# Per-pair buffers for the split and transposed input rows, with the input-row pipeline on the Tensor, Scalar and Vector engines moved earlier

A Trainium2 kernel in raw Bass, reviewed for correctness before it was run.

## The reference

~~~python
import numpy as np
import jax
import jax.numpy as jnp
def _softmax(x, axis=-1):
    return jax.nn.softmax(x, axis=axis)
def _gelu(x):
    return jax.nn.gelu(x, approximate=True)
def _silu(x):
    return jax.nn.silu(x)
def _sigmoid(x):
    return jax.nn.sigmoid(x)
def _layernorm(x, axis=-1, eps=1e-05):
    m = jnp.mean(x, axis=axis, keepdims=True)
    v = jnp.var(x, axis=axis, keepdims=True)
    return (x - m) / jnp.sqrt(v + eps)
def _scatter_add(tgt, idx, src, axis=0):
    return tgt.at[idx].add(src)
def _segment_sum(src, seg, n):
    return jax.ops.segment_sum(src, seg, n)
kernel_name = 'mk_rec_standalone_d1_rec_r8_748985'
def setup_inputs(seed: int=0):
    np.random.seed(seed)
    _w = jnp.asarray
    def _rec_inputs():
        import jax
        import jax.numpy as jnp
        _rk = jax.random.key(seed)
        r_movie_id = jax.random.randint(jax.random.fold_in(_rk, 1), (2048, 1), 145, 999883, jnp.int32)
        r_target_movie_id = jax.random.randint(jax.random.fold_in(_rk, 2), (2048, 1), 238, 999973, jnp.int32)
        return (r_movie_id, r_target_movie_id)
    r_movie_id, r_target_movie_id = _rec_inputs()
    def _L0_rec_setup():
        import jax, jax.numpy as jnp
        import numpy as np
        VOCAB = 125000
        EMBED = 64
        BATCH = 1024
        NUM_SAMPLED = 1024
        NEG_INF = -1000000000.0
        def _log_uniform_expected_count(ids, num_sampled, range_max):
            idsf = ids.astype(jnp.float32)
            p = (jnp.log(idsf + 2.0) - jnp.log(idsf + 1.0)) / jnp.log(float(range_max) + 1.0)
            return -jnp.expm1(num_sampled * jnp.log1p(-p))
        key = jax.random.key(seed)
        k1, k2, k3, k4, k5, k6 = jax.random.split(key, 6)
        movie_id = jax.random.randint(k1, (BATCH, 1), 0, VOCAB, dtype=jnp.int32)
        target_movie_id = jax.random.randint(k2, (BATCH, 1), 0, VOCAB, dtype=jnp.int32)
        sampled_ids = jax.random.randint(k3, (NUM_SAMPLED,), 0, VOCAB, dtype=jnp.int32)
        front_emb = jax.random.normal(k4, (VOCAB, EMBED), dtype=jnp.float32) * 0.05
        after_emb = jax.random.normal(k5, (VOCAB, EMBED), dtype=jnp.float32) * 0.05
        after_bias = jax.random.normal(k6, (VOCAB,), dtype=jnp.float32) * 0.05
        return {'movie_id': movie_id, 'target_movie_id': target_movie_id, 'sampled_ids': sampled_ids, 'front_emb': front_emb, 'after_emb': after_emb, 'after_bias': after_bias}
    _L0_rec_all = _L0_rec_setup()
    _L0_rec_in = {k: v for k, v in _L0_rec_all.items() if k in ('sampled_ids', 'front_emb', 'after_emb', 'after_bias')}
    del _L0_rec_all
    return {'r_movie_id': r_movie_id, 'r_target_movie_id': r_target_movie_id, 'L0_rec_sampled_ids': _L0_rec_in['sampled_ids'], 'L0_rec_front_emb': _L0_rec_in['front_emb'], 'L0_rec_after_emb': _L0_rec_in['after_emb'], 'L0_rec_after_bias': _L0_rec_in['after_bias']}
def reference(r_movie_id, r_target_movie_id, L0_rec_sampled_ids, L0_rec_front_emb, L0_rec_after_emb, L0_rec_after_bias):
    import jax
    import jax.numpy as jnp
    def _L0_rec_ref(movie_id, target_movie_id, sampled_ids, front_emb, after_emb, after_bias):
        import jax, jax.numpy as jnp
        import numpy as np
        VOCAB = 125000
        EMBED = 64
        BATCH = 1024
        NUM_SAMPLED = 1024
        NEG_INF = -1000000000.0
        def _log_uniform_expected_count(ids, num_sampled, range_max):
            idsf = ids.astype(jnp.float32)
            p = (jnp.log(idsf + 2.0) - jnp.log(idsf + 1.0)) / jnp.log(float(range_max) + 1.0)
            return -jnp.expm1(num_sampled * jnp.log1p(-p))
        inputs = front_emb[movie_id[:, 0]]
        labels = target_movie_id[:, 0]
        true_w = after_emb[labels]
        true_b = after_bias[labels]
        samp_w = after_emb[sampled_ids]
        samp_b = after_bias[sampled_ids]
        true_logits = jnp.sum(inputs * true_w, axis=-1) + true_b
        sampled_logits = jnp.einsum('bd,sd->bs', inputs, samp_w) + samp_b
        true_logits = true_logits - jnp.log(_log_uniform_expected_count(labels, NUM_SAMPLED, VOCAB))
        sampled_logits = sampled_logits - jnp.log(_log_uniform_expected_count(sampled_ids, NUM_SAMPLED, VOCAB))[None, :]
        hits = sampled_ids[None, :] == labels[:, None]
        sampled_logits = jnp.where(hits, sampled_logits + NEG_INF, sampled_logits)
        logits = jnp.concatenate([true_logits[:, None], sampled_logits], axis=1)
        loss = jax.nn.logsumexp(logits, axis=1) - logits[:, 0]
        return loss
    y = _L0_rec_ref(r_movie_id, r_target_movie_id, L0_rec_sampled_ids, L0_rec_front_emb, L0_rec_after_emb, L0_rec_after_bias)
    return y
_drawn_inputs = setup_inputs
def setup_inputs(seed=0):
    import zlib
    import numpy as np
    out = dict(_drawn_inputs(seed))
    spreads = {}
    factors = {'L0_rec_front_emb': 8.0, 'L0_rec_after_emb': 8.0, 'L0_rec_after_bias': 7.005}
    for name, (base, spread) in spreads.items():
        noise = np.random.default_rng([zlib.crc32(name.encode()), seed]).standard_normal(out[name].shape)
        drawn = base * np.exp(spread * noise) if base else spread * noise
        out[name] = jnp.asarray(drawn.astype(out[name].dtype))
    for name, factor in factors.items():
        out[name] = (out[name] * factor).astype(out[name].dtype)
    return out
~~~

## The kernel before

This version passed the check below.

~~~python
import math
import numpy as np
import concourse.bass as bass
from concourse import mybir
from concourse.alu_op_type import AluOpType as ALU
from contextlib import ExitStack
P = 128
VOCAB = 125000
EMBED = 64
AUG = EMBED + 1
SAMPLES = 1024
BATCH = 2048
SAMPLE_TILES = SAMPLES // P
TILES = BATCH // P
NEG_INF = -1e9
SLOTS = 3
PAIR = 2
WARM_UP = 6
QUARTERS = 4
GROUP = 4
BANK = 512
CORR = SAMPLE_TILES + TILES
SQRT_HALF = 0.70710677
LOG_P = (0.070376836, -0.1151461, 0.116769984)
LOG_Q = (-0.12420141, 0.14249323, -0.16668057)
LOG_R = (0.20000714, -0.24999994, 0.3333333)
LN2_LOW, LN2_HIGH = -0.00021219444, 0.6933594
def log_uniform_loss(nc, ids, sample_row, front, after, out):
    f32, i32 = mybir.dt.float32, mybir.dt.int32
    ACT = mybir.ActivationFunctionType
    AX = mybir.AxisListType
    ctx = ExitStack()
    with ctx:
        def sb(name, shape, dt=f32):
            return ctx.enter_context(nc.sbuf_tensor(name, shape, dt))
        def sem(name):
            return ctx.enter_context(nc.semaphore(name))
        LAB = SAMPLE_TILES
        MOV = SAMPLE_TILES + TILES
        COLS = MOV + TILES
        id_cols = sb("id_cols", [P, COLS], i32)
        wrap = sb("wrap", [P, COLS])
        wrapped = sb("wrapped", [P, COLS])
        rows = sb("rows", [P, COLS], i32)
        label = sb("label", [P, TILES])
        neg_label = sb("neg_label", [P, TILES])
        sample_ids = sb("sample_ids", [P, SAMPLES], i32)
        ident = sb("ident", [P, P])
        big = sb("big", [P, 1])
        ln_big = sb("ln_big", [P, 1])
        w_rows = sb("w_rows", [P, SAMPLE_TILES, AUG])
        x_rows = sb("x_rows", [P, TILES, AUG])
        t_rows = sb("t_rows", [P, TILES, AUG])
        f32r = mybir.dt.float32r
        w_high = sb("w_high", [P, SAMPLE_TILES, 2, EMBED], f32r)
        w_low = sb("w_low", [P, SAMPLE_TILES, 2, EMBED], f32r)
        wT_high = sb("wT_high", [P, SAMPLES], f32r)
        wT_low = sb("wT_low", [P, SAMPLES], f32r)
        x_split = sb("x_split", [P, 2, PAIR, 2, EMBED], f32r)
        xT = sb("xT", [P, 2, PAIR * P], f32r)
        b_cols = sb("b_cols", [P, SAMPLE_TILES])
        b_split = sb("b_split", [P, SAMPLE_TILES, 2], f32r)
        b_parts = sb("b_parts", [P, SAMPLES], f32r)
        ones = sb("ones", [P, P], f32r)
        masks = sb("masks", [P, TILES, SAMPLES])
        prod = sb("prod", [P, TILES, AUG])
        x12 = sb("x12", [P, 2 * CORR])
        expo = sb("expo", [P, 2 * CORR], i32)
        mant_i = sb("mant_i", [P, 2 * CORR], i32)
        small = sb("small", [P, 2 * CORR])
        expf = sb("expf", [P, 2 * CORR])
        mk = sb("mk", [P, 2 * CORR])
        r = sb("r", [P, 2 * CORR])
        r2 = sb("r2", [P, 2 * CORR])
        r3 = sb("r3", [P, 2 * CORR])
        pa = sb("pa", [P, 2 * CORR])
        pq = sb("pq", [P, 2 * CORR])
        pr = sb("pr", [P, 2 * CORR])
        half = sb("half", [P, 2 * CORR])
        logs = sb("logs", [P, 2 * CORR])
        diff = sb("diff", [P, CORR])
        tt = sb("tt", [P, CORR])
        ser = sb("ser", [P, CORR])
        et = sb("et", [P, CORR])
        quot = sb("quot", [P, CORR])
        sel = sb("sel", [P, CORR], i32)
        neg_id = sb("neg_id", [P, CORR])
        log_count = sb("log_count", [P, CORR])
        row_max = sb("row_max", [P, 2, TILES])
        sums = sb("sums", [P, TILES])
        dots = sb("dots", [P, TILES])
        top = sb("top", [P, TILES])
        shifted = sb("shifted", [P, 2, TILES])
        weights = sb("weights", [P, 2, TILES])
        total = sb("total", [P, TILES])
        log_total = sb("log_total", [P, TILES])
        loss = sb("loss", [P, TILES])
        psum = ctx.enter_context(nc.psum_tensor("psum", [P, 8, BANK], f32))
        def logits(t):
            return psum[:, 2 * (t % SLOTS):2 * (t % SLOTS) + 2, :].rearrange("p a n -> p (a n)")
        def x_bank(u):
            return 2 * SLOTS + u % 2
        ids_in = sem("ids_in")
        row_in = sem("row_in")
        rows_ok = sem("rows_ok")
        consts_ok = sem("consts_ok")
        ident_step = sem("ident_step")
        ident_ok = sem("ident_ok")
        labels_ok = sem("labels_ok")
        w_in = [sem(f"w_in{q}") for q in range(QUARTERS)]
        x_in = [sem(f"x_in{k}") for k in range(2)]
        t_in = [sem(f"t_in{k}") for k in range(GROUP)]
        step = sem("step")
        t_ready = sem("t_ready")
        et_ok = sem("et_ok")
        quot_ok = sem("quot_ok")
        log_count_ok = sem("log_count_ok")
        w_high_ok = sem("w_high_ok")
        w_low_ok = sem("w_low_ok")
        w_turned = sem("w_turned")
        wT_high_ok = sem("wT_high_ok")
        wT_low_ok = sem("wT_low_ok")
        b_split_ok = sem("b_split_ok")
        b_turned = sem("b_turned")
        b_parts_ok = sem("b_parts_ok")
        x_high_ok = sem("x_high_ok")
        x_low_ok = sem("x_low_ok")
        x_turned = sem("x_turned")
        xT_ok = sem("xT_ok")
        logits_ok = sem("logits_ok")
        act_mask = sem("act_mask")
        act_square = sem("act_square")
        dve_mask = sem("dve_mask")
        max_ok = sem("max_ok")
        exp_ok = sem("exp_ok")
        dot_ok = sem("dot_ok")
        shifted_ok = sem("shifted_ok")
        weights_ok = sem("weights_ok")
        total_ok = sem("total_ok")
        log_ok = sem("log_ok")
        loss_ok = sem("loss_ok")
        out_ok = sem("out_ok")
        on_act = lambda t: t in (0, 2, 4, 6, 8, 11, 14)
        act_masks = [t for t in range(TILES) if on_act(t)]
        dve_masks = [t for t in range(TILES) if not on_act(t)]
        block = ctx.enter_context(nc.Block())
        @block.sync
        def _(sp):
            sp.dma_start(id_cols[:, :], ids).then_inc(ids_in, 16)
            sp.dma_start(sample_ids[:, :], sample_row.rearrange("(a n) -> a n", a=1).to_broadcast([P, SAMPLES])).then_inc(row_in, 16)
            sp.wait_ge(loss_ok, 1)
            sp.dma_start(out.rearrange("(p t) -> p t", t=TILES), loss[:, :]).then_inc(out_ok, 16)
            sp.wait_ge(out_ok, 16)
        @block.gpsimd
        def _(pool):
            pool.memset(ident[:, :], 0.0).then_inc(ident_step, 1)
            pool.memset(x_rows[:, :, EMBED], 1.0).then_inc(consts_ok, 1)
            pool.memset(ones[:, :].bitcast(f32), 1.0).then_inc(consts_ok, 1)
            pool.memset(b_parts[:, :].bitcast(f32), 0.0).then_inc(consts_ok, 1)
            pool.wait_ge(ident_step, 1)
            pool.affine_select(out=ident[:, :], in_=ident[:, :], compare_op=ALU.not_equal, fill=1.0,
                               base=0, pattern=[[-1, P]], channel_multiplier=1).then_inc(ident_ok, 1)
            def gather(dst, table, col):
                return pool.indirect_dma_start(dst, None, table,
                                               bass.IndirectOffsetOnAxis(ap=rows[:, col:col + 1], axis=0))
            def x_pair(u):
                if u >= 2:
                    pool.wait_ge(x_in[u % 2], 32 * (u // 2))
                for t in (2 * u, 2 * u + 1):
                    gather(x_rows[:, t, 0:EMBED], front, MOV + t).then_inc(x_in[u % 2], 16)
            def true_row(t):
                g, k = divmod(t, GROUP)
                if g:
                    pool.wait_ge(t_in[k], 16 * g)
                gather(t_rows[:, t, :], after, LAB + t).then_inc(t_in[k], 16)
            pool.wait_ge(rows_ok, 1)
            x_pair(0)
            for j in range(SAMPLE_TILES):
                gather(w_rows[:, j, :], after, j).then_inc(w_in[j // 2], 16)
            for u in range(1, TILES // 2):
                x_pair(u)
            for t in range(TILES):
                true_row(t)
        @block.tensor
        def _(pe):
            pe.wait_ge(ident_ok, 1)
            pe.wait_ge(consts_ok, 3)
            def turn_x(u):
                pe.wait_ge(x_low_ok, u + 1)
                if u >= 2:
                    pe.wait_ge(xT_ok, u - 1)
                for i in range(PAIR):
                    m = nc.tensor.transpose(psum[:, x_bank(u), i * P:(i + 1) * P],
                                            x_split[:, u % 2, i].rearrange("p a d -> p (a d)").bitcast(f32), ident[:, :])
                m.then_inc(x_turned, 1)
            def turn_w(q):
                pe.wait_ge(w_low_ok, q + 1)
                for part, src in enumerate((w_high, w_low)):
                    for i in range(2):
                        m = nc.tensor.transpose(psum[:, 2 * q + part, i * P:(i + 1) * P],
                                                src[:, 2 * q + i].rearrange("p a d -> p (a d)").bitcast(f32), ident[:, :])
                m.then_inc(w_turned, 1)
            def turn_b(q):
                pe.wait_ge(b_split_ok, 1 if q < 3 else 2)
                pe.wait_ge(wT_high_ok, q + 1)
                for i in range(2):
                    m = nc.tensor.transpose(psum[0:2, 2 * q, (2 + i) * P:(3 + i) * P],
                                            b_split[:, 2 * q + i, :].bitcast(f32), ident[:, :])
                m.then_inc(b_turned, 1)
            turn_x(0)
            for _ in range(8):
                nc.tensor.matmul(psum[:, 5, :], ones[:, :], b_parts[:, 0:BANK], start=True, stop=True)
            for q in range(QUARTERS - 1):
                turn_w(q)
            pe.wait_ge(xT_ok, 1)
            for q in range(QUARTERS - 1):
                turn_b(q)
            turn_w(3)
            pe.wait_ge(wT_low_ok, 1)
            for _ in range(2):
                nc.tensor.matmul(psum[:, 1, :], wT_high[:, 0:P], wT_high[:, 0:BANK], start=True, stop=True)
            turn_b(3)
            for _ in range(2):
                nc.tensor.matmul(psum[:, 1, :], wT_high[:, 0:P], wT_high[:, 0:BANK], start=True, stop=True)
            def score(t):
                if t >= SLOTS:
                    pe.wait_ge(exp_ok, t - SLOTS + 1)
                for h in range(2):
                    part = slice(h * BANK, (h + 1) * BANK)
                    o = psum[:, 2 * (t % SLOTS) + h, :]
                    x = xT[:, t // 2 % 2, t % 2 * P:(t % 2 + 1) * P]
                    nc.tensor.matmul(o, x, wT_high[:, part], start=True, stop=False)
                    nc.tensor.matmul(o, x, wT_low[:, part], start=False, stop=False)
                    m = nc.tensor.matmul(o, ones[:, :], b_parts[:, part], start=False, stop=True)
                m.then_inc(logits_ok, 1)
            pe.wait_ge(wT_high_ok, QUARTERS)
            pe.wait_ge(wT_low_ok, QUARTERS)
            pe.wait_ge(b_parts_ok, QUARTERS)
            for u in range(TILES // 2):
                pe.wait_ge(xT_ok, u + 1)
                if u + 1 < TILES // 2:
                    turn_x(u + 1)
                score(2 * u)
                score(2 * u + 1)
        @block.scalar
        def _(act):
            nc.scalar.preload_act_table_set("natural_log_exp_and_others")
            made = [0]
            def square(t):
                nc.scalar.activation(masks[:, t, :], sample_ids[:, :], ACT.Square,
                                     bias=neg_label[:, t:t + 1], scale=1.0).then_inc(act_square, 1)
            def hit(t):
                made[0] += 1
                act.wait_ge(act_square, made[0])
                nc.scalar.activation(masks[:, t, :], masks[:, t, :], ACT.Exp, bias=ln_big[:, 0:1],
                                     scale=-256.0).then_inc(act_mask, 1)
            act.wait_ge(row_in, 16)
            act.wait_ge(labels_ok, 1)
            def raise_w(q):
                act.wait_ge(w_in[q], 32)
                j = slice(2 * q, 2 * q + 2)
                nc.scalar.copy(w_high[:, j], w_rows[:, j, 0:EMBED].rearrange("p j (a d) -> p j a d", a=1)
                               .to_broadcast([P, 2, 2, EMBED])).then_inc(w_high_ok, 1)
            def copy_w(q):
                act.wait_ge(w_turned, q + 1)
                c = slice(2 * q * P, (2 * q + 2) * P)
                nc.scalar.copy(wT_high[:, c], psum[:, 2 * q, 0:2 * P]).then_inc(wT_high_ok, 1)
            def copy_b(q):
                act.wait_ge(b_turned, q + 1)
                c = slice(2 * q * P, (2 * q + 2) * P)
                nc.scalar.copy(b_parts[0:2, c], psum[0:2, 2 * q, 2 * P:4 * P]).then_inc(b_parts_ok, 1)
            def raise_x(u):
                act.wait_ge(x_in[u % 2], 32 * (u // 2 + 1))
                if u >= 2:
                    act.wait_ge(x_turned, u - 1)
                nc.scalar.mul(x_split[:, u % 2, :, 0, :], x_rows[:, 2 * u:2 * u + 2, 0:EMBED], -1.0).then_inc(x_high_ok, 1)
            def copy_x(u):
                act.wait_ge(x_turned, u + 1)
                if u >= 2:
                    act.wait_ge(logits_ok, 2 * u - 2)
                nc.scalar.copy(xT[:, u % 2, :], psum[:, x_bank(u), 0:PAIR * P]).then_inc(xT_ok, 1)
            square(0)
            hit(0)
            raise_x(0)
            square(2)
            hit(2)
            raise_w(0)
            copy_x(0)
            square(4)
            act.wait_ge(t_ready, 1)
            nc.scalar.activation(et[:, :], tt[:, :], ACT.Exp, scale=-1.0).then_inc(et_ok, 1)
            raise_w(1)
            act.wait_ge(quot_ok, 1)
            nc.scalar.activation(log_count[:, :], quot[:, :], ACT.Ln).then_inc(log_count_ok, 1)
            hit(4)
            raise_w(2)
            copy_w(0)
            copy_w(1)
            copy_w(2)
            raise_w(3)
            act.wait_ge(consts_ok, 3)
            copy_b(0)
            copy_b(1)
            copy_b(2)
            copy_w(3)
            copy_b(3)
            raise_x(1)
            square(6)
            hit(6)
            todo = {0: 8, 2: 11, 4: 14}
            def exps(t):
                act.wait_ge(max_ok, t + 1)
                nc.scalar.activation(logits(t), logits(t), ACT.Exp, bias=row_max[:, 0, t:t + 1], scale=-1.0,
                                     accum_out=sums[:, t:t + 1]).then_inc(exp_ok, 1)
            for u in range(TILES // 2):
                if u + 1 < TILES // 2:
                    copy_x(u + 1)
                if u + 2 < TILES // 2:
                    raise_x(u + 2)
                exps(2 * u)
                if u in todo:
                    square(todo[u])
                exps(2 * u + 1)
                if u in todo:
                    hit(todo[u])
            act.wait_ge(shifted_ok, 1)
            nc.scalar.activation(weights[:, :, :], shifted[:, :, :], ACT.Exp).then_inc(weights_ok, 1)
            act.wait_ge(total_ok, 1)
            nc.scalar.activation(log_total[:, :], total[:, :], ACT.Ln).then_inc(log_ok, 1)
        @block.vector
        def _(dve):
            done = [0]
            V = nc.vector
            def link(ins):
                done[0] += 1
                ins.then_inc(step, 1)
                dve.wait_ge(step, done[0])
            todo = list(dve_masks)
            def make_mask():
                if todo:
                    t = todo.pop(0)
                    V.scalar_tensor_tensor(masks[:, t, :], sample_ids[:, :], label[:, t:t + 1],
                                           big[:, 0:1].to_broadcast([P, SAMPLES]), ALU.is_equal,
                                           ALU.mult).then_inc(dve_mask, 1)
            def lower_w(q):
                dve.wait_ge(w_high_ok, q + 1)
                j = slice(2 * q, 2 * q + 2)
                V.tensor_tensor(w_low[:, j], w_rows[:, j, 0:EMBED].rearrange("p j (a d) -> p j a d", a=1)
                                .to_broadcast([P, 2, 2, EMBED]), w_high[:, j].bitcast(f32),
                                ALU.subtract).then_inc(w_low_ok, 1)
            def copy_w(q):
                dve.wait_ge(w_turned, q + 1)
                c = slice(2 * q * P, (2 * q + 2) * P)
                V.tensor_copy(wT_low[:, c], psum[:, 2 * q + 1, 0:2 * P]).then_inc(wT_low_ok, 1)
            def lower_x(u):
                dve.wait_ge(x_high_ok, u + 1)
                V.scalar_tensor_tensor(x_split[:, u % 2, :, 1, :], x_rows[:, 2 * u:2 * u + 2, 0:EMBED], -1.0,
                                       x_split[:, u % 2, :, 0, :].bitcast(f32), ALU.mult, ALU.subtract).then_inc(x_low_ok, 1)
            dve.wait_ge(ids_in, 16)
            link(V.tensor_scalar(wrap[:, :], id_cols[:, :], 0.0, float(VOCAB), ALU.is_lt, ALU.mult))
            link(V.scalar_tensor_tensor(wrapped[:, :], id_cols[:, :], float(VOCAB - 1), wrap[:, :], ALU.min, ALU.add))
            V.tensor_scalar(rows[:, :], wrapped[:, :], 0.0, None, ALU.max).then_inc(rows_ok, 1)
            V.memset(big[:, :], -NEG_INF)
            V.memset(ln_big[:, :], math.log(-NEG_INF))
            V.tensor_scalar(label[:, :], id_cols[:, LAB:MOV], 1.0, None, ALU.mult)
            link(V.tensor_scalar(neg_label[:, :], id_cols[:, LAB:MOV], -1.0, None, ALU.mult))
            V.tensor_scalar(neg_id[:, :], id_cols[:, 0:CORR], 0.0, 3e38, ALU.min, ALU.mult).then_inc(labels_ok, 1)
            V.tensor_scalar(x12[:, 0:CORR], id_cols[:, 0:CORR], 1.0, None, ALU.add)
            link(V.tensor_scalar(x12[:, CORR:], id_cols[:, 0:CORR], 2.0, None, ALU.add))
            bits = x12[:, :].bitcast(i32)
            V.tensor_scalar(expo[:, :], bits, 23, None, ALU.logical_shift_right)
            link(V.tensor_scalar(mant_i[:, :], bits, 0x7fffff, 0x3f000000, ALU.bitwise_and, ALU.bitwise_or))
            m = mant_i[:, :].bitcast(f32)
            V.tensor_scalar(small[:, :], m, SQRT_HALF, None, ALU.is_lt)
            link(V.scalar_tensor_tensor(mk[:, :], m, SQRT_HALF, m, ALU.is_lt, ALU.mult))
            V.scalar_tensor_tensor(expf[:, :], expo[:, :], 126.0, small[:, :], ALU.subtract, ALU.subtract)
            link(V.scalar_tensor_tensor(r[:, :], m, 1.0, mk[:, :], ALU.subtract, ALU.add))
            V.tensor_scalar(pa[:, :], r[:, :], LOG_P[0], LOG_P[1], ALU.mult, ALU.add)
            V.tensor_scalar(pq[:, :], r[:, :], LOG_Q[0], LOG_Q[1], ALU.mult, ALU.add)
            V.tensor_scalar(pr[:, :], r[:, :], LOG_R[0], LOG_R[1], ALU.mult, ALU.add)
            link(V.tensor_tensor(r2[:, :], r[:, :], r[:, :], ALU.mult))
            V.tensor_tensor(pa[:, :], pa[:, :], r[:, :], ALU.mult)
            V.tensor_tensor(pq[:, :], pq[:, :], r[:, :], ALU.mult)
            V.tensor_tensor(pr[:, :], pr[:, :], r[:, :], ALU.mult)
            V.scalar_tensor_tensor(half[:, :], r2[:, :], -0.5, r[:, :], ALU.mult, ALU.add)
            link(V.tensor_tensor(r3[:, :], r2[:, :], r[:, :], ALU.mult))
            link(V.scalar_tensor_tensor(pa[:, :], pa[:, :], LOG_P[2], r3[:, :], ALU.add, ALU.mult))
            link(V.scalar_tensor_tensor(pa[:, :], pq[:, :], LOG_Q[2], pa[:, :], ALU.add, ALU.add))
            link(V.tensor_tensor(pa[:, :], pa[:, :], r3[:, :], ALU.mult))
            link(V.scalar_tensor_tensor(pa[:, :], pr[:, :], LOG_R[2], pa[:, :], ALU.add, ALU.add))
            link(V.tensor_tensor(pa[:, :], pa[:, :], r3[:, :], ALU.mult))
            link(V.scalar_tensor_tensor(pa[:, :], expf[:, :], LN2_LOW, pa[:, :], ALU.mult, ALU.add))
            link(V.tensor_tensor(half[:, :], half[:, :], pa[:, :], ALU.add))
            link(V.scalar_tensor_tensor(logs[:, :], expf[:, :], LN2_HIGH, half[:, :], ALU.mult, ALU.add))
            link(V.tensor_tensor(diff[:, :], logs[:, CORR:], logs[:, 0:CORR], ALU.subtract))
            lower_x(0)
            log_range = math.log(VOCAB + 1.0)
            c = [SAMPLES / (n * log_range ** n) for n in range(1, 7)]
            link(V.tensor_scalar(tt[:, :], diff[:, :], c[5], c[4], ALU.mult, ALU.add))
            link(V.tensor_tensor(tt[:, :], tt[:, :], diff[:, :], ALU.mult))
            for n in (3, 2, 1):
                link(V.scalar_tensor_tensor(tt[:, :], tt[:, :], c[n], diff[:, :], ALU.add, ALU.mult))
            link(V.scalar_tensor_tensor(tt[:, :], tt[:, :], c[0], diff[:, :], ALU.add, ALU.mult))
            e = [(-1.0) ** n / math.factorial(n + 1) for n in range(8)]
            V.tensor_scalar(sel[:, :], tt[:, :], 0.5, None, ALU.is_lt).then_inc(t_ready, 1)
            link(V.tensor_scalar(ser[:, :], tt[:, :], e[7], e[6], ALU.mult, ALU.add))
            link(V.tensor_tensor(ser[:, :], ser[:, :], tt[:, :], ALU.mult))
            for n in (5, 4, 3, 2, 1, 0):
                link(V.scalar_tensor_tensor(ser[:, :], ser[:, :], e[n], tt[:, :], ALU.add, ALU.mult))
            dve.wait_ge(et_ok, 1)
            link(V.tensor_scalar(quot[:, :], et[:, :], -1.0, 1.0, ALU.mult, ALU.add))
            link(V.copy_predicated(quot[:, :], sel[:, :], ser[:, :]))
            V.tensor_tensor(quot[:, :], quot[:, :], neg_id[:, :], ALU.add).then_inc(quot_ok, 1)
            lower_w(0)
            lower_w(1)
            def split_b(j0, j1):
                j = slice(j0, j1)
                link(V.tensor_tensor(b_cols[:, j], log_count[:, j], w_rows[:, j, EMBED], ALU.subtract))
                link(V.tensor_copy(b_split[:, j, 0], b_cols[:, j]))
                V.tensor_tensor(b_split[:, j, 1], b_cols[:, j], b_split[:, j, 0].bitcast(f32), ALU.subtract).then_inc(b_split_ok, 1)
            lower_w(2)
            dve.wait_ge(log_count_ok, 1)
            for q in range(3):
                dve.wait_ge(w_in[q], 32)
            split_b(0, 6)
            copy_w(0)
            copy_w(1)
            copy_w(2)
            dve.wait_ge(w_in[3], 32)
            split_b(6, 8)
            lower_w(3)
            dve.wait_ge(row_in, 16)
            make_mask()
            copy_w(3)
            lower_x(1)
            make_mask()
            def top_logit(t):
                dve.wait_ge(logits_ok, t + 1)
                if on_act(t):
                    dve.wait_ge(act_mask, act_masks.index(t) + 1)
                else:
                    dve.wait_ge(dve_mask, dve_masks.index(t) + 1)
                V.tensor_tensor_reduce(out=logits(t), in0=logits(t), in1=masks[:, t, :],
                                       scale=1.0, scalar=3e38, op0=ALU.add, op1=ALU.min,
                                       accum_out=row_max[:, 0, t:t + 1]).then_inc(max_ok, 1)
            def dot(t):
                g, k = divmod(t, GROUP)
                dve.wait_ge(x_in[t // 2 % 2], 32 * (t // 4 + 1))
                dve.wait_ge(t_in[k], 16 * (g + 1))
                V.tensor_tensor_reduce(out=prod[:, t, :], in0=x_rows[:, t, :], in1=t_rows[:, t, :],
                                       scale=1.0, scalar=0.0, op0=ALU.mult, op1=ALU.add,
                                       accum_out=dots[:, t:t + 1]).then_inc(dot_ok, 1)
            dots_at = {8: 1, 9: 2, 10: 2, 11: 2, 12: 2, 13: 2, 14: 2, 15: 3}
            dots_done = 0
            dve.wait_ge(consts_ok, 3)
            for t in range(TILES):
                top_logit(t)
                if t % 2 and t // 2 + 2 < TILES // 2:
                    lower_x(t // 2 + 2)
                if t % 2 == 0:
                    make_mask()
                for _ in range(dots_at.get(t, 0)):
                    dot(dots_done)
                    dots_done += 1
            dve.wait_ge(dot_ok, TILES)
            link(V.tensor_tensor(row_max[:, 1, :], log_count[:, SAMPLE_TILES:], dots[:, :], ALU.subtract))
            link(V.tensor_tensor(top[:, :], row_max[:, 0, :], row_max[:, 1, :], ALU.min))
            V.tensor_tensor(shifted[:, 0, :], top[:, :], row_max[:, 0, :], ALU.subtract)
            V.tensor_tensor(shifted[:, 1, :], top[:, :], row_max[:, 1, :], ALU.subtract).then_inc(shifted_ok, 1)
            dve.wait_ge(weights_ok, 1)
            dve.wait_ge(exp_ok, TILES)
            link(V.tensor_tensor(total[:, :], sums[:, :], weights[:, 0, :], ALU.mult))
            V.tensor_tensor(total[:, :], total[:, :], weights[:, 1, :], ALU.add).then_inc(total_ok, 1)
            dve.wait_ge(log_ok, 1)
            V.tensor_tensor(loss[:, :], log_total[:, :], shifted[:, 1, :], ALU.subtract).then_inc(loss_ok, 1)
def kernel(**inputs):
    import concourse.bacc as bacc
    from concourse.bass_utils import run_bass_kernel_spmd as run
    nc = bacc.Bacc("TRN2", target_bir_lowering=False, num_devices=1)
    got = {k: np.asarray(v) for k, v in inputs.items()}
    sampled = got["L0_rec_sampled_ids"]
    arrays = {
        "ids": np.concatenate([sampled.reshape(SAMPLE_TILES, P).T, got["r_target_movie_id"].reshape(P, TILES),
                               got["r_movie_id"].reshape(P, TILES)], axis=1),
        "sample_row": sampled,
        "front": got["L0_rec_front_emb"],
        "after": np.concatenate([got["L0_rec_after_emb"], got["L0_rec_after_bias"].reshape(VOCAB, 1)], axis=1),
    }
    arrays = {k: np.ascontiguousarray(a) for k, a in arrays.items()}
    args = [nc.dram_tensor(k, a.shape, mybir.dt.from_np(a.dtype), kind="ExternalInput").ap()
            for k, a in arrays.items()]
    out = nc.dram_tensor("out", (BATCH,), mybir.dt.float32, kind="ExternalOutput").ap()
    log_uniform_loss(nc, *args, out)
    return run(nc, [arrays], core_ids=[0]).results[0]["out"]
~~~

## The change

The change gives each of the eight pairs of input tiles its own slice of `x_split` and `xT`, so the waits that protected the old two-deep buffers can go. With those waits gone, the split, transpose and evacuation of a pair run one step further ahead of scoring. `turn_x(1)` moves ahead of the scoring loop, and each later `turn_x(u + 2)` sits between the two scores of pair `u`. The aim is that the Tensor engine no longer stalls on `xT` at the start of a pair.

~~~diff
--- before.py
+++ after.py
@@ -14,9 +14,9 @@
 TILES = BATCH // P
 NEG_INF = -1e9
 SLOTS = 3
 PAIR = 2
-WARM_UP = 6
+PAIRS = TILES // PAIR
 QUARTERS = 4
 GROUP = 4
 BANK = 512
 CORR = SAMPLE_TILES + TILES
@@ -55,10 +55,10 @@
         w_high = sb("w_high", [P, SAMPLE_TILES, 2, EMBED], f32r)
         w_low = sb("w_low", [P, SAMPLE_TILES, 2, EMBED], f32r)
         wT_high = sb("wT_high", [P, SAMPLES], f32r)
         wT_low = sb("wT_low", [P, SAMPLES], f32r)
-        x_split = sb("x_split", [P, 2, PAIR, 2, EMBED], f32r)
-        xT = sb("xT", [P, 2, PAIR * P], f32r)
+        x_split = sb("x_split", [P, PAIRS, PAIR, 2, EMBED], f32r)
+        xT = sb("xT", [P, PAIRS, PAIR * P], f32r)
         b_cols = sb("b_cols", [P, SAMPLE_TILES])
         b_split = sb("b_split", [P, SAMPLE_TILES, 2], f32r)
         b_parts = sb("b_parts", [P, SAMPLES], f32r)
         ones = sb("ones", [P, P], f32r)
@@ -190,9 +190,9 @@
                 if u >= 2:
                     pe.wait_ge(xT_ok, u - 1)
                 for i in range(PAIR):
                     m = nc.tensor.transpose(psum[:, x_bank(u), i * P:(i + 1) * P],
-                                            x_split[:, u % 2, i].rearrange("p a d -> p (a d)").bitcast(f32), ident[:, :])
+                                            x_split[:, u, i].rearrange("p a d -> p (a d)").bitcast(f32), ident[:, :])
                 m.then_inc(x_turned, 1)
             def turn_w(q):
                 pe.wait_ge(w_low_ok, q + 1)
                 for part, src in enumerate((w_high, w_low)):
@@ -221,15 +221,16 @@
                 nc.tensor.matmul(psum[:, 1, :], wT_high[:, 0:P], wT_high[:, 0:BANK], start=True, stop=True)
             turn_b(3)
             for _ in range(2):
                 nc.tensor.matmul(psum[:, 1, :], wT_high[:, 0:P], wT_high[:, 0:BANK], start=True, stop=True)
+            turn_x(1)
             def score(t):
                 if t >= SLOTS:
                     pe.wait_ge(exp_ok, t - SLOTS + 1)
                 for h in range(2):
                     part = slice(h * BANK, (h + 1) * BANK)
                     o = psum[:, 2 * (t % SLOTS) + h, :]
-                    x = xT[:, t // 2 % 2, t % 2 * P:(t % 2 + 1) * P]
+                    x = xT[:, t // 2, t % 2 * P:(t % 2 + 1) * P]
                     nc.tensor.matmul(o, x, wT_high[:, part], start=True, stop=False)
                     nc.tensor.matmul(o, x, wT_low[:, part], start=False, stop=False)
                     m = nc.tensor.matmul(o, ones[:, :], b_parts[:, part], start=False, stop=True)
                 m.then_inc(logits_ok, 1)
@@ -237,11 +238,11 @@
             pe.wait_ge(wT_low_ok, QUARTERS)
             pe.wait_ge(b_parts_ok, QUARTERS)
             for u in range(TILES // 2):
                 pe.wait_ge(xT_ok, u + 1)
-                if u + 1 < TILES // 2:
-                    turn_x(u + 1)
                 score(2 * u)
+                if u + 2 < TILES // 2:
+                    turn_x(u + 2)
                 score(2 * u + 1)
         @block.scalar
         def _(act):
             nc.scalar.preload_act_table_set("natural_log_exp_and_others")
@@ -270,16 +271,12 @@
                 c = slice(2 * q * P, (2 * q + 2) * P)
                 nc.scalar.copy(b_parts[0:2, c], psum[0:2, 2 * q, 2 * P:4 * P]).then_inc(b_parts_ok, 1)
             def raise_x(u):
                 act.wait_ge(x_in[u % 2], 32 * (u // 2 + 1))
-                if u >= 2:
-                    act.wait_ge(x_turned, u - 1)
-                nc.scalar.mul(x_split[:, u % 2, :, 0, :], x_rows[:, 2 * u:2 * u + 2, 0:EMBED], -1.0).then_inc(x_high_ok, 1)
+                nc.scalar.mul(x_split[:, u, :, 0, :], x_rows[:, 2 * u:2 * u + 2, 0:EMBED], -1.0).then_inc(x_high_ok, 1)
             def copy_x(u):
                 act.wait_ge(x_turned, u + 1)
-                if u >= 2:
-                    act.wait_ge(logits_ok, 2 * u - 2)
-                nc.scalar.copy(xT[:, u % 2, :], psum[:, x_bank(u), 0:PAIR * P]).then_inc(xT_ok, 1)
+                nc.scalar.copy(xT[:, u, :], psum[:, x_bank(u), 0:PAIR * P]).then_inc(xT_ok, 1)
             square(0)
             hit(0)
             raise_x(0)
             square(2)
@@ -305,20 +302,22 @@
             copy_w(3)
             copy_b(3)
             raise_x(1)
             square(6)
+            copy_x(1)
+            raise_x(2)
             hit(6)
             todo = {0: 8, 2: 11, 4: 14}
             def exps(t):
                 act.wait_ge(max_ok, t + 1)
                 nc.scalar.activation(logits(t), logits(t), ACT.Exp, bias=row_max[:, 0, t:t + 1], scale=-1.0,
                                      accum_out=sums[:, t:t + 1]).then_inc(exp_ok, 1)
             for u in range(TILES // 2):
-                if u + 1 < TILES // 2:
-                    copy_x(u + 1)
+                exps(2 * u)
                 if u + 2 < TILES // 2:
-                    raise_x(u + 2)
-                exps(2 * u)
+                    copy_x(u + 2)
+                if u + 3 < TILES // 2:
+                    raise_x(u + 3)
                 if u in todo:
                     square(todo[u])
                 exps(2 * u + 1)
                 if u in todo:
@@ -353,10 +352,10 @@
                 c = slice(2 * q * P, (2 * q + 2) * P)
                 V.tensor_copy(wT_low[:, c], psum[:, 2 * q + 1, 0:2 * P]).then_inc(wT_low_ok, 1)
             def lower_x(u):
                 dve.wait_ge(x_high_ok, u + 1)
-                V.scalar_tensor_tensor(x_split[:, u % 2, :, 1, :], x_rows[:, 2 * u:2 * u + 2, 0:EMBED], -1.0,
-                                       x_split[:, u % 2, :, 0, :].bitcast(f32), ALU.mult, ALU.subtract).then_inc(x_low_ok, 1)
+                V.scalar_tensor_tensor(x_split[:, u, :, 1, :], x_rows[:, 2 * u:2 * u + 2, 0:EMBED], -1.0,
+                                       x_split[:, u, :, 0, :].bitcast(f32), ALU.mult, ALU.subtract).then_inc(x_low_ok, 1)
             dve.wait_ge(ids_in, 16)
             link(V.tensor_scalar(wrap[:, :], id_cols[:, :], 0.0, float(VOCAB), ALU.is_lt, ALU.mult))
             link(V.scalar_tensor_tensor(wrapped[:, :], id_cols[:, :], float(VOCAB - 1), wrap[:, :], ALU.min, ALU.add))
             V.tensor_scalar(rows[:, :], wrapped[:, :], 0.0, None, ALU.max).then_inc(rows_ok, 1)
@@ -433,8 +432,9 @@
             make_mask()
             copy_w(3)
             lower_x(1)
             make_mask()
+            lower_x(2)
             def top_logit(t):
                 dve.wait_ge(logits_ok, t + 1)
                 if on_act(t):
                     dve.wait_ge(act_mask, act_masks.index(t) + 1)
@@ -454,10 +454,10 @@
             dots_done = 0
             dve.wait_ge(consts_ok, 3)
             for t in range(TILES):
                 top_logit(t)
-                if t % 2 and t // 2 + 2 < TILES // 2:
-                    lower_x(t // 2 + 2)
+                if t % 2 and t // 2 + 3 < TILES // 2:
+                    lower_x(t // 2 + 3)
                 if t % 2 == 0:
                     make_mask()
                 for _ in range(dots_at.get(t, 0)):
                     dot(dots_done)
~~~

## The check

The check is the build for the chip, then a run in the instruction-level simulator with its race detector on. The run must end, and the outputs must be finite and agree with the reference within bounds. The ways it can end:

A. it passes
B. a data race: two accesses to the same memory (SBUF, PSUM or DRAM) that nothing orders, a PSUM bank conflict among them
C. a semaphore race: a wait that different increments can meet, or an increment or clear that is not ordered with a wait and can change what the wait sees
D. deadlock or hang: instructions wait on each other for ever, whether the build finds the cycle, the simulator stops, or the run times out
E. NaN or inf turns up in an output or on the way
F. wrong values: finite, but they differ from the reference by more than the check allows
G. a read of memory that was never written or still holds another tile's data, or an access out of bounds
H. the build refuses the kernel: no space, an operand or instruction that the hardware rules do not allow, or a check of the builder such as low-precision accumulation
I. the chip stops the program with an error

## The review, before the run

**Removed waits.** `raise_x` loses its `x_turned` wait and `copy_x` loses its `logits_ok` wait. Both guarded reuse of a `u % 2` slot. Every access is now indexed by `u` (or `t // 2` in `score`) and each slice is written once, so nothing is left to guard. The remaining order for `x_split[:, u]` is Scalar write, `x_high_ok` u+1, Vector write, `x_low_ok` u+1, Tensor read. For `xT[:, u]` it is Scalar write, `xT_ok` u+1, then both scores. No old index remains in the five places that use these buffers.

**PSUM banks 6 and 7.** `turn_x(u)` for u >= 2 still waits for `xT_ok` u-1, which is `copy_x(u-2)`, from u = 3 on the last reader of that bank. `turn_x(2)` into bank 6 comes after `pe.wait_ge(b_parts_ok, QUARTERS)`, so `copy_b(3)` has left the bank. `turn_w(3)` and `turn_b(3)` precede it on the same engine.

**Least trusted place: the early `turn_x(1)`.** It writes bank 7, columns 0:256. `turn_w(3)` put the low weights there, and the Vector engine's `copy_w(3)` reads them. Before the change, `pe.wait_ge(wT_low_ok, QUARTERS)` preceded this write; now that wait comes after it.

What still orders the two is `pe.wait_ge(x_low_ok, u + 1)` with the value 2. Only `lower_x(1)` supplies that second increment, and the Vector stream reads `copy_w(3)` and then `lower_x(1)`. Completion of the later instruction covers the earlier one on an in-order engine.

The passing version already leans on this rule. The memset of `ln_big` has no semaphore, yet Scalar reads it after `labels_ok`. The warm-up reads of `b_parts` are covered by the later `b_turned`. The edge is indirect but real.

**Deadlock before the loop.**
- Scalar runs `copy_b(3)`, `raise_x(1)`, `square(6)`, `copy_x(1)`, `raise_x(2)`, `hit(6)`.
- Vector runs `lower_w(3)`, `copy_w(3)`, `lower_x(1)`, `make_mask`, `lower_x(2)`.
- `copy_x(1)` needs `turn_x(1)`, which needs `lower_x(1)`, which needs `raise_x(1)`, already issued. `lower_x(2)` needs `raise_x(2)`, which follows `copy_x(1)`. There is no cycle.

**Deadlock in the loop.**
- In trip u, Tensor's `turn_x(u+2)` needs `lower_x(u+2)`. Vector issues that after `top_logit(2u-1)`, or before the loop when u = 0.
- That `lower_x` needs `raise_x(u+2)`, which Scalar issues in trip u-1 after `exps(2u-2)` and `copy_x(u+1)`. `copy_x(u+1)` needs `turn_x(u+1)`, issued after `score(2u-2)`.
- `score(2u+1)` waits for `exp_ok` 2u-1, which is `exps(2u-2)`, the first work of Scalar's trip u-1.
- At u = 0, `lower_x(3)` follows `top_logit(1)` and needs `raise_x(3)`. Scalar issues it after `exps(0)` and `copy_x(2)`, and neither depends on `lower_x(3)`. Every edge points backwards.

**Counts.** `raise_x`, `lower_x`, `turn_x` and `copy_x` each run for 0 to 7 in ascending order. The bounds `u + 2 < 8`, `u + 3 < 8` and `t // 2 + 3 < 8` stop at pair 7. All four semaphores end at 8.

**Other semaphores.** `x_in` still has one pair in flight per semaphore, because `x_pair(u)` waits for 32·(u//2). Squares and hits keep their order, so `act_square` and `act_mask` match. `hit(8)`, `hit(11)` and `hit(14)` still precede the trips that use them.

**Accumulation.** The transposes between `score(2u)` and `score(2u+1)` go to banks 6 or 7, while scores use banks 0 to 5. The group of `score(2u)` is already closed with `stop=True`.

**Space and shapes.** `x_split` and `xT` grow from 2 KiB to 8 KiB per partition each. The total is about 120 KiB, of which `masks` takes 64 KiB; that fits the usable SBUF given by the Trainium skill's "SBUF — State Buffer" page. Operand shapes per instruction are unchanged. `WARM_UP` had no user.

**Numerics and unwritten reads.** The arithmetic is the same, and both halves of each `x_split` slice are written before the transpose.

Chances: A 91, B 4, C 1, D 2, E 0.3, F 0.7, G 0.5, H 0.4, I 0.1.

Forecast: A.

## The result

The version passed the check.

## Which parts matter

Each of these was run through the same check:

- the change without its part at lines 18 to 60 (from `WARM_UP = 6`) of the kernel before: was refused by the build ("IndexError: index 2 for dimension 1 is out of range [0, 2) for [128, 2, 2, 2, 64]. Note bass does not support negative indexing. /   line 493, in kernel: log_uniform_loss(nc, *args, out) /   line 184, in log_uniform_loss: @block.tensor")
- the change without its part at lines 274 to 309 (from `if u >= 2:`) of the kernel before: deadlocked ("DeadlockException: Deadlock detected! / simulate(): machine quiescent with 8 timeline(s) still parked — deadlock: /   core 0 I-277: parked on SemWait { wait: SyncWait { sync_type: semaphore, id: 131, ant_name: Some("x_low_ok"), wait_mode: sem_ge_imm, wait_value: Some(3), wait_reg: None }, receive_overhead_ns: 12 }")
- the change without its part at lines 316 to 358 (from `if u + 1 < TILES // 2:`) of the kernel before: failed with a data race ("RaceCondition: Single-core race (core 0) / WRITE(xT) without proper synchronization with prior op WRITE(xT) which is Activation instruction #25, but this WRITE is only synchronized with Activation instructions through #24. / Prior Instruction I-461 : ACT TensorCopy wait:S[x_turned]>=2 out=[dt.float32r@xT_set+256:[[2048, 128], [1, 256]]] in=[dt.float32@psum_set+3584:[[4096, 128], [1, 256]]]  update:S[xT_ok]++1")

## Why

The version passed. Its safety rests on three things: one slice per pair, a prologue and loop on the Scalar engine that match, and an indirect order on bank 7.

**One slice per pair.** `raise_x` lost `act.wait_ge(x_turned, u - 1)`, and `copy_x` lost `act.wait_ge(logits_ok, 2 * u - 2)`. Both guarded the reuse of a `u % 2` slot. Each half of `x_split[:, u]`, and `xT[:, u, :]`, is now written once, so only write-before-read order is left, through `x_high_ok`, `x_low_ok` and `xT_ok` at u + 1.

The larger declarations are essential. Without them the build stopped at "index 2 for dimension 1 is out of range [0, 2) for [128, 2, 2, 2, 64]" in the Tensor block, where `turn_x(2)` indexes `x_split[:, u, i]`. Keeping the `u % 2` index everywhere while dropping the two waits is not run.

**The Scalar prologue.** The version adds `copy_x(1)` and `raise_x(2)` before `hit(6)`, because the loop now starts with `exps(2 * u)`, `copy_x(u + 2)` and `raise_x(u + 3)`. The run left out all of lines 274 to 309, so it also kept the old waits and `u % 2` index in `raise_x` and `copy_x`. Without the two added calls nothing raises pair 2, and the code order is:
- Scalar issues `raise_x(0)` and `raise_x(1)`, so `x_high_ok` stands at 2. It then enters the loop at `exps(0)`, with `raise_x(3)` behind that.
- Vector reaches `lower_x(2)`, with `top_logit(0)` behind it.
- Tensor finishes `score(0)` and reaches `turn_x(2)`.

`lower_x(2)` waits for `x_high_ok` 3, which Scalar can only give after `exps(0)`. `exps(0)` waits for `max_ok` 1, which Vector can only give after `lower_x(2)`. Tensor waits for `x_low_ok` 3, and that is the parked wait the tool printed. The Vector and Scalar waits are read from the code; the tool text shows one of eight timelines.

**The Scalar loop.** With lines 316 to 358 left as they were, the loop keeps its old form and `lower_x` keeps its `u % 2` index. `copy_x(1)` then runs in the prologue and again in trip 0. The detector reported a WRITE against a prior WRITE of `xT`. The prior one waits for `x_turned` 2, reads offset 3584 (7 × 512, bank 7) and writes offset 256 (pair 1).

Counting Scalar compute instructions from `square(0)` as 1, `square(6)` is 24 and `copy_x(1)` is 25. This agrees with "only synchronized with Activation instructions through #24": the wait in `hit(6)` reaches `square(6)` and nothing later. So the detector does not accept Scalar queue order alone between two overlapping writes. The passing version never writes a slice of `xT` twice.

**Bank 7.** `turn_x(1)` now runs before `pe.wait_ge(wT_low_ok, QUARTERS)`. It overwrites columns that Vector's `copy_w(3)` reads. What orders them is `pe.wait_ge(x_low_ok, u + 1)` at 2, whose second increment comes from `lower_x(1)`, placed after `copy_w(3)` in the Vector stream. The pass shows that the detector accepted the order. Moving `lower_x(1)` ahead of `copy_w(3)` would remove that cover (not run).

For `turn_x(2)`, bank 6 was reused by `turn_w(3)` and `turn_b(3)` after `copy_x(0)`, and `pe.wait_ge(b_parts_ok, QUARTERS)` covers its last reader, `copy_b(3)`. From `turn_x(3)` on, `pe.wait_ge(xT_ok, u - 1)` frees the bank: `turn_x(3)` needs `copy_x(1)`.

**Counts.** `raise_x`, `lower_x`, `turn_x` and `copy_x` each run once for pairs 0 to 7 in ascending order. The bounds `u + 2`, `u + 3` and `t // 2 + 3` all end at pair 7.

**Not settled.** No run isolates the bank 7 order or either removed wait. No timing is shown, so whether the Tensor engine stalls less is open.

## On a chip

The pass leaves open whether, on silicon, the read by `copy_w(3)` is always finished when `lower_x(1)` increments `x_low_ok`, since `turn_x(1)` relies on this without waiting for `wT_low_ok` at 4. The Trainium skill's "PSUM — Partial Sum Buffer" page says that two engines on one bank and quadrant at once raise an error and corrupt data, and that an engine-attached increment fires when its own instruction completes. The risk rests on that page and the order in the code; no chip run is shown.

## The review in hindsight

The forecast was right. The deciding step was the bank 7 trace: "What still orders the two is `pe.wait_ge(x_low_ok, u + 1)` with the value 2", followed by the check that `copy_w(3)` stands before `lower_x(1)` in the Vector stream. It saw that the direct wait on `wT_low_ok` had moved behind the write and found the indirect edge that replaced it.

The deadlock trace also matches the runs. The review noted that `lower_x(2)` needs `raise_x(2)`, "which follows `copy_x(1)`". Taking out the part that holds those prologue calls deadlocked, and the wait printed was for the third `x_low_ok`.

The statement that "each slice is written once" is the property whose loss produced the race when the old Scalar loop was kept: pair 1 of `xT` was then written twice. The check that ran each helper "for 0 to 7 in ascending order" would have caught both of these partial versions.

No real flaw shows. The rule that a later completion covers an earlier instruction was argued from places where the passing version already relied on it. The pass agrees with that, though no run isolates it.

## What to carry to other kernels

When a software pipeline is moved one stage earlier, list the calls of each helper over prologue and loop together. A missing index deadlocked here, and an index issued twice was reported as a race, although both writes sat in one engine's queue. Before a reuse wait is dropped, check that the declaration and every index have changed to one slot per trip. When a write moves ahead of a wait, find the semaphore that still covers the last reader and confirm by program order which instruction supplies that increment. Here that instruction is `lower_x(1)`, not the reader `copy_w(3)` itself, and no chip run is shown that confirms that the reader has finished by then.
